# A change to a kernel

A Trainium2 kernel in raw Bass. Each change is traced through the code before it is run; then its result is given, and at the end why.

## The inputs

From the reference program:

~~~python
kernel_name = 'mk_dlrm_tower_d1_rec_r8_135d03'
~~~

The reference program's inputs, by name, type and shape:

~~~text
dense_ctx: float32 [1024, 16]
ids: int32 [1024, 50]
tbl_0: float32 [1000, 300]
tbl_1: float32 [12500, 300]
tbl_2: float32 [1000, 300]
tbl_3: float32 [1000, 300]
tbl_4: float32 [1250, 300]
tbl_5: float32 [12500, 300]
tbl_6: float32 [1250, 300]
tbl_7: float32 [1000, 300]
tbl_8: float32 [1250, 300]
tbl_9: float32 [12500, 300]
tbl_10: float32 [1000, 300]
tbl_11: float32 [12500, 300]
tbl_12: float32 [1250, 300]
tbl_13: float32 [1250, 300]
tbl_14: float32 [1250, 300]
tbl_15: float32 [1250, 300]
tbl_16: float32 [1000, 300]
tbl_17: float32 [1000, 300]
tbl_18: float32 [12500, 300]
tbl_19: float32 [1000, 300]
tbl_20: float32 [1000, 300]
tbl_21: float32 [1000, 300]
tbl_22: float32 [1250, 300]
tbl_23: float32 [1000, 300]
tbl_24: float32 [1000, 300]
tbl_25: float32 [1000, 300]
tbl_26: float32 [1250, 300]
tbl_27: float32 [1000, 300]
tbl_28: float32 [12500, 300]
tbl_29: float32 [1000, 300]
tbl_30: float32 [1000, 300]
tbl_31: float32 [1250, 300]
tbl_32: float32 [1000, 300]
tbl_33: float32 [1000, 300]
tbl_34: float32 [1000, 300]
tbl_35: float32 [1250, 300]
tbl_36: float32 [1250, 300]
tbl_37: float32 [1250, 300]
tbl_38: float32 [1000, 300]
tbl_39: float32 [1250, 300]
tbl_40: float32 [1000, 300]
tbl_41: float32 [1250, 300]
tbl_42: float32 [1250, 300]
tbl_43: float32 [1250, 300]
tbl_44: float32 [1000, 300]
tbl_45: float32 [1000, 300]
tbl_46: float32 [1250, 300]
tbl_47: float32 [1250, 300]
tbl_48: float32 [1250, 300]
tbl_49: float32 [1250, 300]
r_label_embedding: float32 [1024, 200, 300]
W_top1: float32 [216, 512]
b_top1: float32 [512]
W_top2: float32 [512, 256]
b_top2: float32 [256]
W_top3: float32 [256, 1]
L0_rec_w1: float32 [300, 8]
L0_rec_b1: float32 [8]
L0_rec_w2: float32 [8, 1]
L0_rec_w3: float32 [300, 8]
L0_rec_b3: float32 [8]
L0_rec_w4: float32 [8, 1]
L0_rec_w5: float32 [600, 300]
L0_rec_b5: float32 [300]
L0_rec_w6: float32 [300, 300]
L0_rec_b6: float32 [300]
L0_rec_w7: float32 [44850, 300]
L0_rec_b7: float32 [300]
L0_rec_w8: float32 [600, 300]
L0_rec_b8: float32 [300]
L0_rec_v: float32 [300, 4]
~~~

## The kernel

This version passes the check below. Parts that the changes do not touch are left out, as marked.

~~~python
from contextlib import ExitStack
import numpy as np
import concourse.bass as bass
from concourse import mybir
F32 = mybir.dt.float32
I32 = mybir.dt.int32
ALU = mybir.AluOpType
ACT = mybir.ActivationFunctionType
AX_X = mybir.AxisListType.X
P = 128
BATCH, FIELDS, EMB, LABELS, RANK, HIDDEN = 1024, 50, 300, 200, 4, 8
CTX, TOP1, TOP2 = 16, 512, 256
TILES = BATCH // P
PAD = float(-2 ** 32 + 1)
DISTANCES = EMB // 2
FINE = 5
# ... lines 17 to 21 left out
PHASE_ROWS = [P, P, COARSE * LEFT, 3 * THIRD]
UNITS = sum(n for _, n in PARTS)
CHUNKS = UNITS * FINE
STAGGER = PART_AT[3]
STARTS = [UNITS * (t // 2) + STAGGER * (t % 2) for t in range(TILES)]
# ... lines 27 to 32 stand in the diff
FG = 5
NFG = FIELDS // FG
HALF = 2 * FG
HALVES = NFG
SLAB = 8
SLABS = LABELS // SLAB
# ... lines 39 to 45 stand in the diff
QC, QCN = 120, 2 * EMB // 120
EC, ECN = 100, EMB // 100
ZW = LABELS + CTX
ZC, ZCN = ZW // 2, 2
M1, M2 = TOP1 // P, TOP2 // P
CONSTS, FOLD_CONSTS = 8, 6
FILLS = (FINE + 1) // 2
CHAIN = 8
# ... lines 54 to 64 stand in the diff
    return sum(u % UNITS >= at for at in PART_AT) - 1
def part_count(u):
    return u // UNITS * len(PARTS) + part_of(u)
# ... lines 68 to 76 left out
def hh_at(t):
    return t % 2 * 2 + t // 2 % 2
def gathers(t):
    return 16 * FG * (t // 2 + 1)
def wsums_before(t):
    return sum(DVE0) + (t - 1) * 2 * FIELDS if t else 0
# ... lines 83 to 88 stand in the diff
    dots = [("dots", t, h) for t in range(1, TILES) for h in range(HALVES)]
    rest = [item for t in range(1, TILES) for item in
            [("mask", t, 0), ("normalise", t, 0)] + [("wsums", t, h) for h in range(HALVES)] + [("pooled", t, 0)]]
    slabs = [("slab", t, s) for t in range(TILES) for s in range(SLABS)]
    now = c = abs_tick = normalise_at = 0
    mask_at = {}
# ... lines 95 to 101 stand in the diff
        if switch is not None and n >= switch:
            if n < switch + X_SLOTS:
                return weighed[TILES - 1, HALVES - 1]
# ... lines 105 to 110 stand in the diff
            held = bool(rest) and c > STARTS[rest[0][1]] - 8
            if now >= due and not held:
                now = max(now, ended[c - RING]) + CROSS[len(active(c))]
                begun[c] = max(ended[c - 1], now + 15)
# ... lines 115 to 120 left out
        item, at = None, 1e9
        if rest:
            item, at = rest[0], 0
# ... lines 124 to 131 left out
        slab, slab_at = None, 1e9
# ... lines 133 to 184 left out
BEFORE, ITEMS, TAIL, POOL_TICKS, LOADS, SWITCH = plan()
LABELLED = {item[1]: u for u in range(TOTAL) for item in ITEMS[u] if item[::2] == ("slab", SLABS - 1)}
BY_POOL = [(TILES - 1) * SLABS + s for s in range(1, SLABS, 3)]
# ... lines 188 to 190 left out
ROWS_BEFORE, _rows = {}, JUNK
for _item in [("dots", 0, h) for h in range(HALVES)] + BEFORE + [i for u in ITEMS for i in u] + TAIL:
    ROWS_BEFORE[_item] = _rows
# ... lines 194 to 197 left out
    turn, slot = divmod(n - SWITCH + SLOTS, END_SLOTS)
    return slot, turn + (SWITCH // SLOTS if slot < SLOTS else 1)
def schedule():
    at = {}
# ... lines 202 to 213 left out
    late = []
    tops = ("zt", "h1", "h2", "y")
    for t in range(TILES):
# ... lines 217 to 219 left out
            tick += 1
        if tick + 16 > TOTAL * FINE:
            late.append(t)
# ... lines 223 to 229 stand in the diff
            copies.setdefault(tick - 2, []).append(("f7s", of, 0))
        if name == "fill" and phase_of(of)[0] >= 2:
            copies.setdefault(tick - 2, []).append(("dup", of, n))
# ... lines 233 to 235 left out
def dlrm_tower(nc, ids, tables, labels, ctx_in, w_score, b_rep, w5, w6, b7_in, w7, w8a_in, w8b,
               v_i, v_j, top1, bias1, top2, bias2, top3, ident_in, y_out):
    with ExitStack() as ctx:
        def sb(name, shape, dt=F32):
            return ctx.enter_context(nc.sbuf_tensor(name, shape, dt))
        def ps(name, shape):
            return ctx.enter_context(nc.psum_tensor(name, shape, F32))
        def sem(name):
            return ctx.enter_context(nc.semaphore(name))
        ident = sb("ident", [P, P])
        w5_sb = sb("w5_sb", [QC + 1, QCN, EMB])
        w68 = sb("w68", [EC + 1, ECN, EMB])
        w8_sb = sb("w8_sb", [EC + 1, ECN, EMB])
        top1_sb = sb("top1_sb", [ZC, ZCN, TOP1])
        bias1_sb = sb("bias1_sb", [P, M1])
        top2_sb = sb("top2_sb", [P, M1, TOP2])
        bias2_sb = sb("bias2_sb", [P, M2])
# ... lines 253 to 255 left out
        score_u = sb("score_u", [P, 2, EMB + 1])
# ... lines 257 to 261 left out
        top, ntop, exsum, rsum, top_a, exsum_a, factor = (columns[:, i, :] for i in range(7))
        score = sb("score", [P, 2, 2, FIELDS])
        empty = sb("empty", [P, FIELDS], I32)
        ex = sb("ex", [P, 2, FIELDS])
        qa = sb("qa", [P, 2, 2, EMB])
        q = sb("q", [P, 2 * EMB])
# ... lines 268 to 274 stand in the diff
        big = sb("big", [P, 2 * ECN * P])
        small = sb("small", [P, EMB])
        qt = big[:, 0:QCN * P]
        f7t, ht = (big[:, n * ECN * P:(n + 1) * ECN * P] for n in range(2))
        ones = big[96:P, (QCN - 1) * P:2 * ECN * P]
        h1t = big[:, 0:M1 * P]
        f7s = small[:, 0:EMB]
        zt = small[0:ZC, 0:ZCN * P]
        h2t = small[:, 0:M2 * P]
# ... lines 284 to 287 left out
        at = [0]
# ... lines 289 to 293 left out
        score_w = early(HIDDEN, 2, EMB + 1)
        score_v = early(HIDDEN, 2, P)
        w6t = early(EC, ECN, EMB + 1)
        w8a = early(EC, ECN, EMB)
        b7 = early(EC + 1, ECN, EC + 1)
        junk = sb("junk", [P, JUNK, EMB])
        z = sb("z", [P, TILES, ZW])
        acc = ps("acc", [P, 3, 512])
        coarse = ps("coarse", [P, 2, 512])
        misc = ps("misc", [P, 512])
        heads = ps("heads", [P, 2, 512])
        score_consts = sem("score_consts")
        fold_consts = sem("fold_consts")
        g_consts = sem("g_consts")
        ident_loaded = sem("ident_loaded")
        consts = sem("consts")
        filled = sem("filled")
        g_ready = sem("g_ready")
        ids_loaded = sem("ids_loaded")
        first_ids = sem("first_ids")
        gathered = [[sem(f"gathered{parity}_{j}") for j in range(NFG)] for parity in range(2)]
        abs_done = sem("abs_done")
        rows_done = sem("rows_done")
        exp1_done = sem("exp1_done")
        chain = sem("chain")
        ntop_ready = sem("ntop_ready")
        exp2_done = sem("exp2_done")
        wsum_done = sem("wsum_done")
        diag_ready = sem("diag_ready")
        diag_used = sem("diag_used")
        first_sums = sem("first_sums")
        factor_ready = sem("factor_ready")
        q_ready = sem("q_ready")
        cross_ready = sem("cross_ready")
        w7_loaded = [sem(f"w7_loaded{i}") for i in range(W7_RING)]
        picked_ready = sem("picked_ready")
        coarse_ready = sem("coarse_ready")
        fine_ready = sem("fine_ready")
        chunk_ready = sem("chunk_ready")
        unit_used = sem("unit_used")
        pe_step = sem("pe_step")
        copied = sem("copied")
        out8_ready = sem("out8_ready")
        slab_loaded = [sem(f"slab_loaded{i}") for i in range(END_SLOTS)]
# ... lines 338 to 344 stand in the diff
        def row_of(t, n):
            return lab[:, n, :] if t == 1 and n < LAB_FIELDS else x[:, n, :]
        def slab_place(slot):
# ... lines 348 to 353 stand in the diff
            step = hh_at(tiles[-1]) - hh_at(tiles[0])
            return bass.AP(tensor=cols.tensor, offset=cols.offset,
                           ap=[list(cols.ap[0]), [max(step, 1) * HH, len(tiles)]]
                           + [list(dim) for dim in tail])
# ... lines 358 to 363 stand in the diff
            def copy(self, name, u, n):
                if name == "fill":
                    self.fine += 1
                elif name == "out8":
                    self.out8 += 1
# ... lines 369 to 375 stand in the diff
        def _(sp):
            sp.dma_start(ids_sb[:, 0, :], ids[0:P, :]).then_inc(first_ids, 16)
            sp.dma_start(score_w, w_score).then_inc(score_consts, 16)
            sp.dma_start(score_v, b_rep).then_inc(score_consts, 16)
            sp.dma_start(v_rows[:, 0, :], v_i).then_inc(g_consts, 16)
            sp.dma_start(v_rows[:, 1, :], v_j).then_inc(g_consts, 16)
            sp.dma_start(ident[:], ident_in).then_inc(ident_loaded, 16)
            last = ECN - 1
            for dst, src in ((w6t, w6), (w8a, w8a_in), (w8_sb[0:EC], w8b[0:EC]), (b7[0:EC], b7_in[0:EC]),
                             (w8_sb[EC:EC + 1, last, :], w8b[EC:EC + 1, last, :]),
                             (b7[EC:EC + 1, last, :], b7_in[EC:EC + 1, last, :])):
                sp.dma_start(dst, src).then_inc(fold_consts, 16)
            last = QCN - 1
            for dst, src in ((w5_sb[0:QC], w5[0:QC]), (w5_sb[QC:QC + 1, last, :], w5[QC:QC + 1, last, :]),
                             (top1_sb[:], top1), (top2_sb[:], top2), (bias1_sb[:], bias1),
                             (bias2_sb[:], bias2), (top3_sb[:], top3), (z[:, :, LABELS:ZW], ctx_in)):
                sp.dma_start(dst, src).then_inc(consts, 16)
            for kind, n in LOADS:
                if kind == "w7":
                    if n >= W7_RING:
                        sp.wait_ge(unit_used, n - W7_RING + 1)
                    sp.dma_start(w7_sb[:, n % W7_RING, :], w7[n % UNITS]).then_inc(w7_loaded[n % W7_RING], 16)
# ... lines 398 to 400 left out
                if n < SLOTS:
                    sp.wait_ge(wsum_done, wsums_before(1) + 2 * SLAB * (n + 1))
                elif SWITCH <= n < SWITCH + X_SLOTS:
                    sp.wait_ge(wsum_done, wsums_before(TILES))
                else:
                    held = n - SLOTS if n < SWITCH else n - END_SLOTS
                    if held in BY_POOL:
                        sp.wait_ge(sums_done, SLAB * (BY_POOL.index(held) + 1))
                    else:
                        sp.wait_ge(rows_done, ROWS_BEFORE["slab", held // SLABS, held % SLABS] + SLAB)
                sp.dma_start(slab_place(slot).rearrange("p k e -> p (k e)"),
                             label_rows[t, :, s * SLAB * EMB:(s + 1) * SLAB * EMB]
                             ).then_inc(slab_loaded[slot], 16)
        @block.gpsimd
        def _(pool):
# ... lines 416 to 418 left out
            def gather(t, n):
# ... lines 420 to 422 left out
                ).then_inc(gathered[t % 2][n // FG], 16)
# ... lines 424 to 426 left out
            pool.wait_ge(copied, ECN + 1)
            for n in range(LAB_FIELDS):
                gather(1, n)
            pool.wait_ge(wsum_done, sum(DVE0))
# ... lines 431 to 436 stand in the diff
                        pool.wait_ge(wsum_done, wsums_before(t - 1) + 2 * FG * (n // FG + 1))
                    gather(t, n)
            for t in (TILES - 2, TILES - 1):
                for j in range(NFG):
                    pool.wait_ge(gathered[t % 2][j], gathers(t))
            pool.wait_ge(out8_ready, TILES)
            row8 = out8[:, (TILES - 1) % OUT8, :]
            row8 = bass.AP(tensor=row8.tensor, offset=row8.offset,
                           ap=[list(row8.ap[0]), [0, SLAB], [1, EMB]])
            for n in BY_POOL:
                slot, loads = slab_slot(n)
                pool.wait_ge(slab_loaded[slot], 16 * loads)
                pool.tensor_tensor(slab_place(slot), slab_place(slot), row8, ALU.mult).then_inc(multiplied, 1)
        @block.vector
        def _(dve):
            dve.memset(ones, 1.0).then_inc(filled, 1)
            dve.memset(pads[:], PAD).then_inc(filled, 1)
            for r in range(JUNK):
                dve.memset(junk[:, r, :], 0.0).then_inc(rows_done, 1)
            dve.wait_ge(filled, 2)
            dve.wait_ge(copied, 1)
            def make_g():
                dve.wait_ge(g_consts, 32)
                dve.tensor_tensor(v_rows[:, 0, :], v_rows[:, 0, :], v_rows[:, 1, :],
                                  ALU.mult).then_inc(g_ready, 1)
                dve.wait_ge(g_ready, 1)
                dve.tensor_reduce(g_all[:], v_rows[:, 0, :].rearrange("p (n r) -> p n r", r=RANK),
                                  AX_X, ALU.add).then_inc(g_ready, 1)
            def row(count, in0, in1, out):
                dve.wait_ge(rows_done, count - JUNK + 1)
                dve.scalar_tensor_tensor(junk[:, count % JUNK, :], in0, 1.0, in1, ALU.mult, ALU.mult,
                                         accum_out=out).then_inc(rows_done, 1)
# ... lines 469 to 476 left out
            def mask(t):
                dve.wait_ge(abs_done, FIELDS * (t + 1))
# ... lines 479 to 487 left out
                dve.tensor_scalar(ntop, top, -1.0, None, ALU.mult).then_inc(ntop_ready, 1)
# ... lines 489 to 496 left out
            def weigh(t, k, n, head, part):
                if k < 4:
                    dve.tensor_scalar(part, row_of(t, n), ex[:, head, n:n + 1], None,
                                      ALU.mult).then_inc(wsum_done, 1)
                else:
                    dve.wait_ge(wsum_done, wsums_before(t) + k - 3)
                    dve.scalar_tensor_tensor(part, row_of(t, n), ex[:, head, n:n + 1], part,
                                             ALU.mult, ALU.add).then_inc(wsum_done, 1)
# ... lines 505 to 507 left out
            def pooled(t):
                dve.wait_ge(wsum_done, wsums_before(t + 1))
                dve.wait_ge(pe_step, Q_TURNED[t - 1])
                dve.tensor_tensor(q[:].rearrange("p (h e) -> p h e", h=2), qa[:, 0], qa[:, 1],
                                  ALU.add).then_inc(q_ready, 1)
                dve.wait_ge(q_ready, t + 1)
            def first_top(group, top, before):
                fields = GROUPS[group]
                lo, hi = fields[0], fields[-1] + 1
                dve.wait_ge(abs_done, hi)
# ... lines 518 to 520 left out
                dve.wait_ge(chain, before + 1)
# ... lines 522 to 524 left out
                dve.wait_ge(chain, before + 3)
                dve.tensor_reduce(top, score[:, 0, :, lo:hi], AX_X, ALU.max).then_inc(chain, 1)
                dve.wait_ge(chain, before + 4)
            def first_group():
                dve.memset(columns[:, 2:4, :], 0.0).then_inc(chain, 1)
                first_top(0, top_a, 1)
                dve.tensor_scalar(ntop, top_a, -1.0, None, ALU.mult).then_inc(ntop_ready, 1)
            def weigh_first(i):
# ... lines 533 to 536 left out
                if i < 4:
                    dve.tensor_scalar(part, x[:, n, :], ex[:, head, n:n + 1], None,
                                      ALU.mult).then_inc(wsum_done, 1)
                else:
                    dve.wait_ge(wsum_done, i - 3)
                    dve.scalar_tensor_tensor(part, x[:, n, :], ex[:, head, n:n + 1], part,
                                             ALU.mult, ALU.add).then_inc(wsum_done, 1)
            def second_group():
                first_top(1, top, 5)
                dve.tensor_tensor(top, top, top_a, ALU.max).then_inc(chain, 1)
                dve.wait_ge(chain, 10)
                dve.wait_ge(exp2_done, 2)
# ... lines 549 to 557 stand in the diff
                dve.wait_ge(chain, 11)
                dve.tensor_tensor(rsum, rsum, exsum, ALU.add).then_inc(chain, 1)
                dve.wait_ge(chain, 12)
                dve.reciprocal(rsum, rsum).then_inc(chain, 1)
                dve.wait_ge(chain, 13)
                for head in range(2):
                    dve.tensor_scalar(ex[:, head, NA:FIELDS], ex[:, head, NA:FIELDS], rsum[:, head:head + 1],
# ... lines 565 to 571 stand in the diff
                                      ALU.mult).then_inc(first_sums, 1)
                for i in range(DVE0[1]):
                    n, head = BY_DVE[1][i // 2], i % 2
                    part = sums[1 - i // 2 % 2][:, head, :]
                    if i < 2:
                        dve.tensor_scalar(part, x[:, n, :], ex[:, head, n:n + 1], None,
# ... lines 578 to 591 stand in the diff
            def cross(u):
                if begins_part(u):
                    dve.wait_ge(fine_ready, FILLS * (part_count(u) + 1))
                dve.wait_ge(coarse_ready, u + 1)
                if u >= RING:
# ... lines 597 to 603 stand in the diff
                                  fine[0:rows, part_count(u) % PLACES, :, slot * P:(slot + n) * P],
# ... lines 605 to 617 stand in the diff
                    row(ROWS_BEFORE["slab", t, s] + k, slab_place(slot)[:, k, :], row8,
                        z[:, t, s * SLAB + k:s * SLAB + k + 1])
            def take(items):
# ... lines 621 to 648 left out
        @block.tensor
        def _(pe):
            steps = Steps()
# ... lines 652 to 657 stand in the diff
                    pe.wait_ge(fine_ready, steps.fine)
                if steps.out8:
# ... lines 660 to 671 stand in the diff
                rows = PHASE_ROWS[phase]
                for m in range(2 * n, min(2 * n + 2, FINE)):
                    for t in active(u):
                        dst = misc[0:rows, (m % 2 * 2 + t % 2) * P:(m % 2 * 2 + t % 2 + 1) * P]
                        if phase < 2:
                            start = (EMB, P)[phase] - m
                            last = pe.transpose(dst, hh[:, hh_at(t), start:start + P], ident[:])
                        else:
                            last = pe.transpose(dst, dup[:, m % 2, t % 2, 0:rows], ident[:])
# ... lines 681 to 683 left out
            def turn_q(t):
                pe.wait_ge(q_ready, t + 1)
                for c in range(QCN):
                    dst = scratch(t)[0:QC, c * P:(c + 1) * P] if c < 4 else misc[0:QC, 0:P]
# ... lines 688 to 696 left out
            def turn_f7(t):
                for c in range(ECN):
                    pe.transpose(scratch(t)[0:EC, c * P:(c + 1) * P], f7s[:, c * EC:(c + 1) * EC], ident[:])
                for c in range(ECN):
                    last = pe.transpose(misc[0:EC, c * P:(c + 1) * P],
                                        hh[:, hh_at(t), c * EC:(c + 1) * EC], ident[:])
                done(last)
            def make_out8(t):
                dst = scratch(t)[:, 0:EMB]
                for c in range(ECN):
                    pe.matmul(dst, f7t[0:EC, c * P:(c + 1) * P], w8_sb[0:EC, c, :], start=c == 0, stop=False)
                for c in range(ECN):
                    rows = EC + (c == ECN - 1)
# ... lines 710 to 716 stand in the diff
                for c in range(ZCN):
                    last = pe.transpose(misc[0:ZC, c * P:(c + 1) * P], z[:, t, c * ZC:(c + 1) * ZC], ident[:])
                done(last)
            def make_h1(bank):
                for m in range(M1):
                    for c in range(ZCN):
                        last = pe.matmul(acc[:, bank, m * P:(m + 1) * P], top1_sb[:, c, m * P:(m + 1) * P],
                                         zt[:, c * P:(c + 1) * P], start=c == 0, stop=c == ZCN - 1)
                done(last)
            def make_h2():
                for m in range(M2):
                    for c in range(M1):
                        last = pe.matmul(misc[:, m * P:(m + 1) * P], top2_sb[:, c, m * P:(m + 1) * P],
                                         h1t[:, c * P:(c + 1) * P], start=c == 0, stop=c == M1 - 1)
                done(last)
            def make_y():
                for c in range(M2):
                    last = pe.matmul(misc[0:1, 0:P], top3_sb[:, c:c + 1], h2t[:, c * P:(c + 1) * P],
# ... lines 735 to 745 stand in the diff
                    turn_q(of)
                elif name == "h":
                    make_h(of)
                elif name == "f7t":
                    turn_f7(of)
                elif name == "out8":
# ... lines 752 to 757 stand in the diff
                    make_h2()
                elif name == "y":
                    make_y()
                steps.copy(name, of, n)
            pe.wait_ge(score_consts, 32)
            for head in range(2):
                last = pe.matmul(heads[:, head, 0:EMB + 1], score_v[:, head, :], score_w[:, head, :],
                                 start=True, stop=True)
            done(last)
            pe.wait_ge(fold_consts, 16 * FOLD_CONSTS)
            pe.wait_ge(filled, 2)
            for m in range(ECN):
                cols = EC + (m == ECN - 1)
                for c in range(ECN):
                    last = pe.matmul(acc[0:cols, m, 0:EMB], w6t[:, c, m * EC:m * EC + cols], w8a[:, c, :],
                                     start=c == 0, stop=m < ECN - 1 and c == ECN - 1)
            for c in range(ECN):
                rows = EC + (c == ECN - 1)
                last = pe.matmul(acc[0:EC + 1, ECN - 1, 0:EMB], b7[0:rows, c, :], w8_sb[0:rows, c, :],
# ... lines 777 to 779 left out
            pe.wait_ge(copied, steps.copied)
            for group, sums in enumerate((acc[:, 1:3], coarse)):
                for i in range(PE0[group]):
                    n, head = BY_PE[group][i // 2], i % 2
                    k = sum(PE0[:group]) + i
                    pe.wait_ge(diag_ready, k + 1)
                    pe.matmul(sums[:, head, 0:EMB], diag[:, k % DIAGS, :], x[:, n, :],
# ... lines 787 to 795 stand in the diff
                pe.wait_ge(w7_loaded[u % W7_RING], 16 * (u // W7_RING + 1))
                for m in range(FINE):
                    pe.wait_ge(chunk_ready, u * FINE + m + 1)
                    for t in tiles:
                        last = pe.matmul(acc[:, t % 3, 0:EMB],
                                         prod[0:rows, u % RING, m, t % 2 * P:(t % 2 + 1) * P],
                                         w7_sb[0:rows, u % W7_RING, m * EMB:(m + 1) * EMB],
                                         start=u == STARTS[t] and m == 0,
# ... lines 804 to 811 stand in the diff
            for name, of, n in END_BURSTS:
                burst(name, of, n, TILES % 3)
        @block.scalar
        def _(act):
            steps = Steps()
            def turned():
                steps.pe += 1
                act.wait_ge(pe_step, steps.pe)
            def copy(out, in_, func=ACT.Copy, **kw):
                act.activation(out, in_, func, **kw).then_inc(copied, 1)
# ... lines 822 to 836 stand in the diff
                slot, tiles = slots_of(u)
                start, width = ((2 * P + THIRD, LEFT), (2 * P, THIRD))[phase - 2]
                times = PHASE_ROWS[phase] // width
                for m in range(2 * n, min(2 * n + 2, FINE)):
# ... lines 841 to 843 left out
            def copy_fine(u, n):
                rows = rows_of(u)
                slot, tiles = slots_of(u)
                ms = range(2 * n, min(2 * n + 2, FINE))
                made = misc[0:rows, 0:len(ms) * 2 * P].rearrange("p (m b) -> p m b", b=2 * P)
                act.activation(fine[0:rows, part_count(u) % PLACES, ms[0]:ms[-1] + 1,
                                    slot * P:(slot + tiles) * P],
# ... lines 851 to 856 stand in the diff
                elif name == "dup":
                    repeat_fine(of, n)
                else:
                    turned()
# ... lines 861 to 865 left out
                elif name == "h":
                    copy(hh[:, hh_at(of), 0:EMB], acc[:, of % 3, 0:EMB])
                    copy(hh[:, hh_at(of), EMB:HH], acc[:, of % 3, 0:HH - EMB])
                    act.wait_ge(copied, made + 2)
                elif name == "f7t":
                    copy(f7t[0:EC, :], acc[0:EC, of % 3, 0:ECN * P])
                    copy(ht[0:EC, :], misc[0:EC, 0:ECN * P])
                elif name == "out8":
                    if of >= OUT8:
# ... lines 875 to 880 stand in the diff
                    for m in range(M1):
                        copy(h1t[:, m * P:(m + 1) * P], acc[:, bank, m * P:(m + 1) * P], ACT.Relu,
                             bias=bias1_sb[:, m:m + 1])
                elif name == "h2":
                    for m in range(M2):
                        copy(h2t[:, m * P:(m + 1) * P], misc[:, m * P:(m + 1) * P], ACT.Relu,
                             bias=bias2_sb[:, m:m + 1])
                elif name == "y":
                    if of:
                        act.wait_ge(y_stored, 16 * of)
                    copy(y_sb[:], misc[0:1, 0:P])
                    act.wait_ge(copied, made + 1)
                    act.dma_start(y_out[of * P:(of + 1) * P, :].rearrange("b o -> o b"),
                                  y_sb[:]).then_inc(y_stored, 16)
                steps.copy(name, of, n)
            def sum_abs(t, n):
                act.wait_ge(gathered[t % 2][n // FG], gathers(t))
                if FIELDS * t + n >= 2:
                    act.wait_ge(abs_done, FIELDS * t + n - 1)
                act.activation(heads[:, n % 2, 0:EMB], row_of(t, n), ACT.Abs,
                               accum_out=absum[:, t % 2, n:n + 1]).then_inc(abs_done, 1)
            def sum_rows(n):
                act.wait_ge(multiplied, n + 1)
                slot, _ = slab_slot(BY_POOL[n])
                for k in range(SLAB):
                    column = BY_POOL[n] % SLABS * SLAB + k
                    product = slab_place(slot)[:, k, :]
                    act.activation(product, product, ACT.Copy,
                                   accum_out=z[:, TILES - 1, column:column + 1]).then_inc(sums_done, 1)
            def exp_scores(t, fields=range(FIELDS)):
                act.wait_ge(rows_done, ROWS_BEFORE["dots", t, fields[-1] // FG] + HALF)
                for head in range(2):
                    scores = score[:, t % 2, head, fields[0]:fields[-1] + 1]
                    act.activation(scores, scores, ACT.Exp,
                                   bias=score_u[:, head, EMB:EMB + 1]).then_inc(exp1_done, 1)
# ... lines 916 to 921 left out
            def exp_first(group):
                act.wait_ge(ntop_ready, group + 1)
                lo, hi = GROUPS[group][0], GROUPS[group][-1] + 1
                if group:
                    act.activation(factor[:, 0:1], top_a[:, 0:1], ACT.Exp, bias=ntop[:, 0:1]).then_inc(
                        factor_ready, 1)
                    act.activation(factor[:, 1:2], top_a[:, 1:2], ACT.Exp, bias=ntop[:, 1:2]).then_inc(
                        factor_ready, 1)
                for head in range(2):
                    act.activation(ex[:, head, lo:hi], score[:, 0, head, lo:hi], ACT.Exp,
                                   bias=ntop[:, head:head + 1],
                                   accum_out=(exsum if group else exsum_a)[:, head:head + 1]
                                   ).then_inc(exp2_done, 1)
            def make_diags(group, some):
                for i in some:
                    n, head = BY_PE[group][i // 2], i % 2
                    k = sum(PE0[:group]) + i
                    if k >= DIAGS:
                        act.wait_ge(diag_used, k - DIAGS + 1)
                    act.activation(diag[:, k % DIAGS, :], ident[:], ACT.Copy,
                                   scale=ex[:, head, n:n + 1]).then_inc(diag_ready, 1)
            turned()
            copy(score_u[:], heads[:, :, 0:EMB + 1])
            act.wait_ge(copied, 1)
            def abs_group(j):
                for n in range(j * FG, (j + 1) * FG):
                    sum_abs(0, n)
            for j in range(3):
                abs_group(j)
# ... lines 951 to 955 left out
            act.wait_ge(copied, steps.copied)
            for j in range(3, NA // FG):
                abs_group(j)
            exp_scores(0, GROUPS[0])
# ... lines 960 to 972 stand in the diff
                sum_abs(1, n)
            for name, of, n in HEAD_BURSTS:
                respond(name, of, n, 0)
                if name == "qt":
# ... lines 977 to 983 stand in the diff
            for u in range(TOTAL):
                rows = rows_of(u)
                slot, n = slots_of(u)
                act.wait_ge(cross_ready, u + 1)
                for m in range(FINE):
                    chunk = prod[0:rows, u % RING, m, slot * P:(slot + n) * P]
# ... lines 990 to 997 stand in the diff
                    for name, t, i in POOL_TICKS.get(tick, ()):
                        if name == "abs":
# ... lines 1000 to 1010 left out
            act.wait_ge(y_stored, 16 * TILES)
# ... lines 1012 to 1027 left out
    row_of = lo * EMB - lo * (lo + 1) // 2 - lo - 1 + hi
# ... lines 1029 to 1080 left out
~~~

## The check

Each version is built for the chip and then run in the instruction-level simulator with its race detector on. The run must end, and the outputs must be finite and agree with the reference within bounds. A version can fail by a data race, a semaphore race, a deadlock, NaN or inf, wrong values, a read of memory that it has not written, or a refusal by the build. The simulator fills memory that was never written with NaN and refuses most reads of bytes that still belong to an earlier tile.

## Change 1, to the kernel above

~~~diff
--- before.py
+++ after.py
@@ -27,6 +27,7 @@
 ENDS = [at + UNITS for at in STARTS]
 TOTAL = ENDS[-1]
 RING = 3
+PICKED, COARSE_RING, AHEAD = 4, 4, 3
 W7_RING = 4
 PLACES = 3
 HH = 448
@@ -39,7 +40,7 @@
 SLOTS = 3
 X_SLOTS = FIELDS // SLAB
 END_SLOTS = X_SLOTS + SLOTS
-OUT8 = 3
+OUT8 = 2
 DIAGS = 5
 JUNK = 4
 LAB_FIELDS = SLOTS * SLAB
@@ -54,11 +55,12 @@
 HEAD_ABS = 2 * FG
 NA = 30
 GROUPS = [range(NA), range(NA, FIELDS)]
-BY_DVE = [range(22, NA), range(40, FIELDS)]
-BY_PE = [range(22), range(NA, 40)]
+BY_DVE = [range(22, NA), range(38, FIELDS)]
+BY_PE = [range(22), range(NA, 38)]
 DVE0 = [2 * len(fields) for fields in BY_DVE]
 PE0 = [2 * len(fields) for fields in BY_PE]
 CHAIN0 = 16
+LAST_OUT8 = (TILES - 2) % 3
 def active(u):
     return sorted((t for t in range(TILES) if STARTS[t] <= u < ENDS[t]), key=lambda t: t % 2)
 def part_of(u):
@@ -83,6 +85,7 @@
 COST = {"dots": 40, "wsums": 45, "slab": 32, "mask": 15, "normalise": 8, "pooled": 9}
 CROSS, UNIT, GATHER, LOAD_W7, LOAD_SLAB = (0, 8, 14), (0, 29, 57), 70, 20, 33
 FIRST_CROSS, GATHERED, FIRST_GATHER, PACE = 45, -230, 63, 75
+SECOND_GATHER = 20
 def plan():
     before, items, tail = [], [[] for _ in range(TOTAL)], []
     pool_ticks, loads = {}, [(0, "w7", u) for u in range(W7_RING)]
@@ -95,7 +98,7 @@
     begun, ended = {}, {-1: FIRST_CROSS, -2: 0, -3: 0}
     landed, weighed, slab_end, slab_ready, switch = {}, {}, [], {}, None
     gather_end = GATHERED
-    for t, j in [(1, j) for j in range(NFG)] + [(2, j) for j in range(LAB_FIELDS // FG)]:
+    for t, j in [(1, j) for j in range(NFG)]:
         gather_end += FIRST_GATHER
         landed[t, j] = gather_end + 20
     def slot_free(n):
@@ -105,6 +108,10 @@
             return slab_end[n - END_SLOTS]
         return slab_end[n - SLOTS] if n >= SLOTS else weighed.get((1, HALVES - 1), 1e9)
     while c < TOTAL or len(slab_end) < len(slabs):
+        if c == SECOND_GATHER and (2, 0) not in landed:
+            for j in range(LAB_FIELDS // FG):
+                gather_end = max(gather_end, now) + GATHER
+                landed[2, j] = gather_end + 25
         u, nslab, due, held = c - 1, len(slab_end), 1e9, False
         if c < TOTAL:
             due = FIRST_CROSS if c < 2 else begun[c - 2] + 0.45 * UNIT[len(active(c - 2))]
@@ -223,7 +230,12 @@
             continue
         for n, name in enumerate(tops):
             at[tick + 4 * n] = (name, t, 0)
-    end = [("f7t", TILES - 1, 0), ("out8", TILES - 1, 0)] + [(name, t, 0) for t in late for name in tops]
+    at[TOTAL * FINE - 9] = ("last_h", TILES - 1, 0)
+    at[TOTAL * FINE - 5] = ("last_f6", TILES - 1, 0)
+    end = [("last_f7", TILES - 1, 0), ("last_out8", TILES - 1, 0)]
+    end += [(name, t, 0) for t in late[:-1] for name in tops]
+    end += [(name, TILES - 1, 0) for name in ("zt", "last_h1", "last_h2", "y")]
+    assert late[-1] == TILES - 1
     copies = {}
     for tick, (name, of, n) in sorted(at.items()):
         if name == "f7t":
@@ -268,7 +280,7 @@
         hh = sb("hh", [P, 4, HH])
         fine = sb("fine", [P, PLACES, FINE, 2 * P])
         dup = sb("dup", [P, 2, 2, P])
-        picked = sb("picked", [P, RING, 2, P])
+        picked = sb("picked", [P, PICKED, 2, P])
         prod = sb("prod", [P, RING, FINE, 2 * P])
         w7_sb = sb("w7_sb", [P, W7_RING, FINE * EMB])
         out8 = sb("out8", [P, OUT8, EMB])
@@ -338,7 +350,6 @@
         y_stored = sem("y_stored")
         multiplied = sem("multiplied")
         sums_done = sem("sums_done")
-        copy_ready = sem("copy_ready")
         v_rows = prod[:].rearrange("p r m b -> p (r m b)")[:, 0:2 * CHUNKS * RANK].rearrange(
             "p (two n) -> p two n", two=2)
         label_rows = labels.rearrange("(t p) k e -> t p (k e)", p=P)
@@ -348,6 +359,9 @@
             if slot < SLOTS:
                 return lab[:, slot * SLAB:(slot + 1) * SLAB, :]
             return x[:, (slot - SLOTS) * SLAB:(slot - SLOTS + 1) * SLAB, :]
+        def coarse_place(u):
+            at = u % COARSE_RING // 2 * 2 * P
+            return coarse[:, u % 2, at:at + 2 * P]
         def hh_cols(u, start, *tail):
             tiles = active(u)
             cols = hh[:, bass.ds(hh_at(tiles[0]), 1), bass.ds(start, 1)]
@@ -358,6 +372,7 @@
         HEAD_BURSTS = [("qt", 0, 0), ("h", 0, 0)] + [("fill", 0, n) for n in range(FILLS)]
         steps_in_order = HEAD_BURSTS + [BURSTS[tick] for tick in sorted(BURSTS)] + END_BURSTS
         Q_TURNED = {t: 3 + steps_in_order.index(("qt", t, 0)) for t in range(TILES)}
+        LAST_OUT8_MADE = 3 + steps_in_order.index(("last_out8", TILES - 1, 0))
         class Steps:
             def __init__(self):
                 self.pe = self.copied = self.fine = self.out8 = 0
@@ -369,7 +384,8 @@
                 elif name == "dup":
                     self.copied += len(range(2 * n, min(2 * n + 2, FINE)))
                 else:
-                    self.copied += {"f7s": 1, "qt": 2, "h": 2, "f7t": 2, "zt": 1, "h1": M1, "h2": M2,
+                    self.copied += {"last_h": 1, "last_f6": 0, "last_f7": 1, "last_out8": 0, "last_h1": M1, "last_h2": M2,
+                                    "f7s": 1, "qt": 2, "h": 2, "f7t": 2, "zt": 1, "h1": M1, "h2": M2,
                                     "y": 1}[name]
         block = ctx.enter_context(nc.Block())
         @block.sync
@@ -431,6 +447,7 @@
             pool.wait_ge(diag_used, sum(PE0))
             for n in range(LAB_FIELDS, FIELDS):
                 gather(1, n)
+            pool.wait_ge(unit_used, SECOND_GATHER)
             for t in range(2, TILES):
                 for n in range(FIELDS):
                     if t > 2 and n % FG == 0 or t == 2 and n >= LAB_FIELDS and (n == LAB_FIELDS or n % FG == 0):
@@ -549,9 +566,6 @@
                 dve.tensor_scalar(ntop, top, -1.0, None, ALU.mult).then_inc(ntop_ready, 1)
                 dve.wait_ge(wsum_done, DVE0[0])
                 dve.tensor_tensor(qa[:, 0], qa[:, 0], qa[:, 1], ALU.add).then_inc(first_sums, 1)
-                dve.wait_ge(first_sums, 1)
-                dve.wait_ge(diag_used, PE0[0])
-                dve.tensor_tensor(qa[:, 0], qa[:, 0], acc[:, 1:3, 0:EMB], ALU.add).then_inc(first_sums, 1)
                 dve.wait_ge(exp2_done, 4)
                 dve.wait_ge(factor_ready, 2)
                 dve.tensor_tensor(rsum, exsum_a, factor, ALU.mult).then_inc(chain, 1)
@@ -565,7 +579,7 @@
                                       None, ALU.mult).then_inc(chain, 1)
                 dve.tensor_tensor(factor, factor, rsum, ALU.mult).then_inc(chain, 1)
                 dve.wait_ge(chain, 16)
-                dve.wait_ge(first_sums, 2)
+                dve.wait_ge(first_sums, 1)
                 sums = [qa[:, 1], q[:].rearrange("p (h e) -> p h e", h=2)]
                 for head in range(2):
                     dve.tensor_scalar(sums[0][:, head, :], qa[:, 0, head, :], factor[:, head:head + 1], None,
@@ -578,14 +592,20 @@
                                           ALU.mult).then_inc(wsum_done, 1)
                         continue
                     if i < 4:
-                        dve.wait_ge(first_sums, 3 + head)
+                        dve.wait_ge(first_sums, 2 + head)
                     else:
                         dve.wait_ge(wsum_done, DVE0[0] + i - 3)
                     dve.scalar_tensor_tensor(part, x[:, n, :], ex[:, head, n:n + 1], part,
                                              ALU.mult, ALU.add).then_inc(wsum_done, 1)
                 dve.wait_ge(wsum_done, sum(DVE0))
+                dve.wait_ge(diag_used, PE0[0])
+                for head in range(2):
+                    dve.scalar_tensor_tensor(sums[0][:, head, :], acc[:, 1 + head, 0:EMB],
+                                             factor[:, head:head + 1], sums[0][:, head, :],
+                                             ALU.mult, ALU.add).then_inc(first_sums, 1)
+                dve.wait_ge(first_sums, 5)
                 dve.tensor_tensor(qa[:, 0], sums[0], sums[1], ALU.add).then_inc(first_sums, 1)
-                dve.wait_ge(first_sums, 5)
+                dve.wait_ge(first_sums, 6)
                 dve.wait_ge(diag_used, sum(PE0))
                 dve.tensor_tensor(sums[1], qa[:, 0], coarse[:, :, 0:EMB], ALU.add).then_inc(q_ready, 1)
                 dve.wait_ge(q_ready, 1)
@@ -597,7 +617,7 @@
                     dve.wait_ge(unit_used, u - RING + 1)
                 rows = rows_of(u)
                 slot, n = slots_of(u)
-                window = coarse[0:rows, u % 2, slot * P:(slot + n) * P]
+                window = coarse_place(u)[0:rows, slot * P:(slot + n) * P]
                 window = bass.AP(tensor=window.tensor, offset=window.offset,
                                  ap=[list(window.ap[0]), [0, FINE], [1, n * P]])
                 dve.tensor_tensor(prod[0:rows, u % RING, :, slot * P:(slot + n) * P],
@@ -605,13 +625,12 @@
                                   window, ALU.mult).then_inc(cross_ready, 1)
             def slab(t, s):
                 row8 = out8[:, t % OUT8, :]
-                if s == 0:
+                if t == TILES - 1:
+                    row8 = acc[:, LAST_OUT8, 0:EMB]
+                    if s == 0:
+                        dve.wait_ge(pe_step, LAST_OUT8_MADE)
+                elif s == 0:
                     dve.wait_ge(out8_ready, t + 1)
-                if t == TILES - 1:
-                    if s == 0:
-                        dve.tensor_copy(heads[:, 0, 0:EMB], row8).then_inc(copy_ready, 1)
-                        dve.wait_ge(copy_ready, 1)
-                    row8 = heads[:, 0, 0:EMB]
                 slot, loads = slab_slot(t * SLABS + s)
                 dve.wait_ge(slab_loaded[slot], 16 * loads)
                 for k in range(SLAB):
@@ -652,6 +671,9 @@
             def done(ins):
                 ins.then_inc(pe_step, 1)
                 steps.pe += 1
+            def keep_busy(bank, count):
+                for _ in range(count):
+                    pe.matmul(acc[:, bank, 0:EMB], ident[:], w7_sb[:, 0, 0:EMB], start=True, stop=True)
             def after_copies():
                 pe.wait_ge(copied, steps.copied)
                 if steps.fine:
@@ -660,12 +682,12 @@
                     pe.wait_ge(out8_ready, steps.out8)
             def turn_coarse(u):
                 pe.wait_ge(picked_ready, u + 1)
-                if u >= 2:
-                    pe.wait_ge(cross_ready, u - 1)
+                if u >= COARSE_RING:
+                    pe.wait_ge(cross_ready, u - COARSE_RING + 1)
                 rows = rows_of(u)
                 for t in active(u):
-                    last = pe.transpose(coarse[0:rows, u % 2, t % 2 * P:(t % 2 + 1) * P],
-                                        picked[:, u % RING, t % 2, 0:rows], ident[:])
+                    last = pe.transpose(coarse_place(u)[0:rows, t % 2 * P:(t % 2 + 1) * P],
+                                        picked[:, u % PICKED, t % 2, 0:rows], ident[:])
                 last.then_inc(coarse_ready, 1)
             def turn_fine(u, n):
                 phase, _ = phase_of(u)
@@ -710,7 +732,43 @@
                     last = pe.matmul(dst, ht[0:rows, c * P:(c + 1) * P], w68[0:rows, c, :],
                                      start=False, stop=c == ECN - 1)
                 done(last)
+            def turn_h(t):
+                for c in range(ECN):
+                    last = pe.transpose(misc[0:EC, c * P:(c + 1) * P],
+                                        hh[:, hh_at(t), c * EC:(c + 1) * EC], ident[:])
+                done(last)
+            def make_last_f6(t):
+                for c in range(ECN):
+                    rows = EC + (c == ECN - 1)
+                    last = pe.matmul(acc[:, LAST_OUT8, 0:EMB], ht[0:rows, c * P:(c + 1) * P], w68[0:rows, c, :],
+                                     start=c == 0, stop=False)
+                done(last)
+            def turn_last_f7():
+                for c in range(ECN):
+                    last = pe.transpose(misc[0:EC, c * P:(c + 1) * P], f7s[:, c * EC:(c + 1) * EC], ident[:])
+                done(last)
+            def make_last_out8():
+                for c in range(ECN):
+                    last = pe.matmul(acc[:, LAST_OUT8, 0:EMB], f7t[0:EC, c * P:(c + 1) * P], w8_sb[0:EC, c, :],
+                                     start=False, stop=c == ECN - 1)
+                done(last)
+            def make_last_h1():
+                for m in range(M1):
+                    for c in range(ZCN):
+                        last = pe.matmul(acc[:, TILES % 3, m * P:(m + 1) * P], top1_sb[:, c, m * P:(m + 1) * P],
+                                         zt[:, c * P:(c + 1) * P], start=c == 0, stop=c == ZCN - 1)
+                    done(last)
+            def make_last_h2(before):
+                for c in range(M1):
+                    pe.wait_ge(copied, before + c + 1)
+                    for m, dst in enumerate((misc, acc[:, LAST_OUT8, :])):
+                        last = pe.matmul(dst[:, 0:P], top2_sb[:, c, m * P:(m + 1) * P], h1t[:, c * P:(c + 1) * P],
+                                         start=c == 0, stop=c == M1 - 1)
+                done(last)
             def turn_z(t):
+                if t == TILES - 1:
+                    pe.wait_ge(rows_done, ROWS_BEFORE["slab", t, SLABS - 1] - 2 * SLAB)
+                    keep_busy((TILES - 1) % 3, 8)
                 pe.wait_ge(rows_done, ROWS_BEFORE["slab", t, SLABS - 1] + SLAB)
                 if t == TILES - 1:
                     pe.wait_ge(sums_done, SLAB * len(BY_POOL))
@@ -735,11 +793,14 @@
                                      start=c == 0, stop=c == M2 - 1)
                 done(last)
             def burst(name, of, n, bank):
-                if name == "f7t":
+                if name in ("f7t", "last_f7"):
                     steps.copy("f7s", of, n)
                 if name == "fill" and phase_of(of)[0] >= 2:
                     steps.copy("dup", of, n)
-                after_copies()
+                if name == "last_h2":
+                    make_last_h2(steps.copied - M1)
+                else:
+                    after_copies()
                 if name == "fill":
                     turn_fine(of, n)
                 elif name == "qt":
@@ -752,6 +813,16 @@
                     make_out8(of)
                 elif name == "zt":
                     turn_z(of)
+                elif name == "last_h":
+                    turn_h(of)
+                elif name == "last_f6":
+                    make_last_f6(of)
+                elif name == "last_f7":
+                    turn_last_f7()
+                elif name == "last_out8":
+                    make_last_out8()
+                elif name == "last_h1":
+                    make_last_h1()
                 elif name == "h1":
                     make_h1(bank)
                 elif name == "h2":
@@ -787,9 +858,11 @@
                               start=i < 2, stop=i >= PE0[group] - 2).then_inc(diag_used, 1)
             pe.wait_ge(ident_loaded, 16)
             pe.wait_ge(consts, 16 * CONSTS)
+            pe.wait_ge(w7_loaded[0], 16)
+            keep_busy(0, 8)
             for name, of, n in HEAD_BURSTS:
                 burst(name, of, n, 0)
-            for u in range(2):
+            for u in range(AHEAD):
                 turn_coarse(u)
             for u in range(TOTAL):
                 rows, tiles = rows_of(u), active(u)
@@ -804,8 +877,8 @@
                                          stop=u == ENDS[t] - 1 and m == FINE - 1)
                     if m == FINE - 1:
                         last.then_inc(unit_used, 1)
-                    if m == 0 and u + 2 < TOTAL:
-                        turn_coarse(u + 2)
+                    if m == 0 and u + AHEAD < TOTAL:
+                        turn_coarse(u + AHEAD)
                     if u * FINE + m in BURSTS:
                         name, of, n = BURSTS[u * FINE + m]
                         burst(name, of, n, (max(t for t in range(TILES) if STARTS[t] <= u) + 1) % 3)
@@ -822,15 +895,15 @@
             def pick_window(u):
                 phase, k = phase_of(u)
                 slot, n = slots_of(u)
-                out = picked[:, u % RING, slot:slot + n, :]
+                out = picked[:, u % PICKED, slot:slot + n, :]
                 if phase < 2:
                     cols = hh_cols(u, P * phase + FINE * k + 1, [1, P])
                 else:
                     start, windows, width = ((2 * P + THIRD, COARSE, LEFT), (2 * P, 3, THIRD))[phase - 2]
                     cols = hh_cols(u, start + windows * FINE * k + 1, [FINE, windows], [1, width])
                     out = out[:, :, 0:windows * width].rearrange("p t (k n) -> p t k n", k=windows)
-                if u >= RING:
-                    act.wait_ge(coarse_ready, u - RING + 1)
+                if u >= PICKED:
+                    act.wait_ge(coarse_ready, u - PICKED + 1)
                 act.activation(out, cols, ACT.Copy).then_inc(picked_ready, 1)
             def repeat_fine(u, n):
                 phase, _ = phase_of(u)
@@ -851,6 +924,14 @@
                                made[:, :, slot * P:(slot + tiles) * P], ACT.Copy).then_inc(fine_ready, 1)
             def respond(name, of, n, bank):
                 made = steps.copied
+                if name == "last_f6":
+                    return turned()
+                if name == "last_h1":
+                    for m in range(M1):
+                        turned()
+                        copy(h1t[:, m * P:(m + 1) * P], acc[:, TILES % 3, m * P:(m + 1) * P], ACT.Relu,
+                             bias=bias1_sb[:, m:m + 1])
+                    return steps.copy(name, of, n)
                 if name == "f7s":
                     act.wait_ge(unit_used, ENDS[of])
                     copy(f7s, acc[:, of % 3, 0:EMB])
@@ -875,6 +956,16 @@
                         act.wait_ge(rows_done, ROWS_BEFORE["slab", of - OUT8, SLABS - 1] + SLAB)
                     act.activation(out8[:, of % OUT8, :], acc[:, of % 3, 0:EMB],
                                    ACT.Copy).then_inc(out8_ready, 1)
+                elif name == "last_h":
+                    copy(ht[0:EC, :], misc[0:EC, 0:ECN * P])
+                elif name == "last_f7":
+                    copy(f7t[0:EC, :], misc[0:EC, 0:ECN * P])
+                elif name == "last_out8":
+                    act.wait_ge(rows_done, ROWS_BEFORE["slab", of - OUT8, SLABS - 1] + SLAB)
+                    act.activation(out8[:, of % OUT8, :], acc[:, LAST_OUT8, 0:EMB], ACT.Copy).then_inc(out8_ready, 1)
+                elif name == "last_h2":
+                    for m, made_at in enumerate((misc, acc[:, LAST_OUT8, :])):
+                        copy(h2t[:, m * P:(m + 1) * P], made_at[:, 0:P], ACT.Relu, bias=bias2_sb[:, m:m + 1])
                 elif name == "zt":
                     copy(zt, misc[0:ZC, 0:ZCN * P])
                 elif name == "h1":
@@ -960,13 +1051,14 @@
             exp_first(0)
             act.wait_ge(ident_loaded, 16)
             act.wait_ge(exp2_done, 2)
-            late = range(NA // FG, NFG)
-            for i, j in enumerate(late):
-                make_diags(0, range(PE0[0] * i // (len(late) + 1), PE0[0] * (i + 1) // (len(late) + 1)))
+            for j, some in zip(range(NA // FG, NFG), ((0, 11), (11, 21), (21, 31), (31, 34))):
+                make_diags(0, range(*some))
                 abs_group(j)
-            make_diags(0, range(PE0[0] * len(late) // (len(late) + 1), PE0[0]))
+            make_diags(0, range(34, 38))
             exp_scores(0, GROUPS[1])
+            make_diags(0, range(38, 40))
             exp_first(1)
+            make_diags(0, range(40, PE0[0]))
             act.wait_ge(chain, 16)
             make_diags(1, range(PE0[1]))
             for n in range(HEAD_ABS // 2):
@@ -977,7 +1069,7 @@
                     for n in range(HEAD_ABS // 2, HEAD_ABS):
                         sum_abs(1, n)
                 if name == "h":
-                    for u in range(RING):
+                    for u in range(PICKED):
                         pick_window(u)
             act.wait_ge(g_ready, 2)
             act.wait_ge(consts, 16 * CONSTS)
@@ -990,8 +1082,8 @@
                     pair = u % UNITS * FINE + m
                     act.activation(chunk, chunk, ACT.Copy,
                                    scale=g_all[0:rows, pair:pair + 1]).then_inc(chunk_ready, 1)
-                    if m == 1 and u + RING < TOTAL:
-                        pick_window(u + RING)
+                    if m == 1 and u + PICKED < TOTAL:
+                        pick_window(u + PICKED)
                     tick = u * FINE + m
                     for name, of, i in COPIES.get(tick, ()):
                         respond(name, of, i, (max(t for t in range(TILES) if STARTS[t] <= u) + 1) % 3)
~~~

### Trace

1. Hunks in order.
- Constants: PICKED=4, COARSE_RING=4, AHEAD=3, OUT8 3→2. BY_DVE/BY_PE move fields 38 and 39 to DVE. LAST_OUT8=(8-2)%3=0.
- plan(): SECOND_GATHER=20; tile 2's early gather is modelled later.
- schedule(): last_h at TOTAL*FINE-9, last_f6 at -5, and a new END list.
- Buffers: `picked` gets 4 slots and `out8` 2; semaphore copy_ready is removed.
- coarse_place: bank u%2, column 0 or 256.
- LAST_OUT8_MADE and the Steps counts.
- Pool waits on unit_used 20.
- DVE: the acc 1:3 add moves after the wsums, renumbering first_sums.
- cross() and slab(): new PSUM windows.
- PE: keep_busy, turn_coarse, last_* functions, turn_z, burst, AHEAD loop.
- ACT: pick_window, respond, make_diags order, PICKED loops.

2. Space. `picked` grows by 2*128*4 = 1024 bytes per partition and `out8` shrinks by 300*4 = 1200. PSUM tensors are unchanged at 3+2+1+2 = 8 banks. Space closes.

3. Does the picked ring lose a window? ACT picks 0..3 in the head. In unit u at m==1 it issues `pick_window(u + PICKED)`, which waits `coarse_ready, u - PICKED + 1` with its own u. For window 4 that is coarse_ready>=1, so slot 0 has been transposed. A middle window, 20, waits 17, so slot 0's window 16 is finished. The last, TOTAL-1, is picked in unit TOTAL-5. PE's turn_coarse(u+3) waits picked_ready u+4, met by a pick from unit u-1. No cycle arises. The lines placing each later `h` burst (202 to 213) are left out, so its one-unit earlier use cannot be checked there.

4. Does the coarse ring overwrite live bytes? Windows 0,1,2,3 go to (bank 0, col 0), (1,0), (0,256), (1,256); window 4 returns to (0,0). turn_coarse(4) waits `cross_ready, u - COARSE_RING + 1` = 1, so cross(0) has read it. turn_coarse(20) waits 17. A bank holds 512 fp32, and 256+256 fits exactly. Bytes are ordered.

5. Do two engines now meet in a coarse bank? turn_coarse(u+3) follows unit u's first matmuls, so cross(u) is complete, but cross(u+1) may be running. Windows u+1 and u+3 share a bank, at different columns. The old wait, cross_ready>=u-1, kept the bank exclusive; the new one does not. The Trainium skill's PSUM page calls simultaneous access to one bank and quadrant a collision on hardware even at different columns. This is a real possible bank conflict. The bytes do not overlap, and the transposes start no accumulation whose bits could be lost.

6. First tile sums. BY_PE gives PE0=[44,16], and BY_DVE gives DVE0=[16,24]. first_sums: the qa add makes 1, the two head scalings 2 and 3, and `first_sums, 2 + head` matches. After wsum_done 40 and diag_used 44, two scalar_tensor_tensor instructions make 4 and 5; the combine makes 6. Each has one PSUM tensor input, acc bank 1 or 2, and an SBUF scalar and tensor, which is legal. Could PE overwrite banks 1 and 2 meanwhile? Group 1 writes coarse, keep_busy(0,8) writes bank 0, and turn_q(0) waits q_ready 1. Values hold: (PE+DVE)*factor is distributed.

7. Diags. Ranges 0–11, 11–21, 21–31, 31–34, 34–38, 38–40, 40–44 cover 44 once, in order. exp_scores comes before 38–40, but its rows come from DVE dots that need abs groups already issued. exp_first(1) feeds exp2_done 4 without needing diags 40–43. No cycle shows.

8. keep_busy. Its operands are ident (waited) and w7_sb slot 0 (`w7_loaded[0], 16`); the next load into that slot waits unit_used 4-4+1 = 1. Bank 0's earlier fold product comes before `copied`, which PE has waited for. Later start=True matmuls replace the junk. The late call uses bank 7%3 = 1, whose f7s was copied before turn_last_f7.

9. Final MLP fold. turn_h fills misc and ACT copies ht; make_last_f6 starts bank 0, tile 6's bank, after its out8 was counted. make_last_out8 adds start=False in the same bank. Intervening last_f7 transposes use misc, so bank 0's written bits survive. ht is at big columns 384–767 and f7t at 0–383; the ones row serves w68's bias chunk. A normal h1t occupies 0–511, overlapping ht; a scheduled h1 satisfies tick+16<=TOTAL*FINE, hence h1 lies at -12 or earlier, before -9. A scheduled h2 could still read h1t at -8; the lines choosing the tick are partly left out.

10. pe_step. Each of last_h, last_f6, last_f7, last_out8 makes one increment, and ACT's generic branch or `return turned()` takes one. last_h1 makes four and ACT calls turned() four times. Q_TURNED's offset 3 gives the right LAST_OUT8_MADE. Copied counts are 1,0,1,0,4,2, matching M1=4, M2=2. make_last_h2's base is steps.copied-4, so c waits for h1t chunk c. The ACT end loop (1000 to 1010), which must supply f7s, is left out.

11. last_out8 is not added to steps.out8. Can last_h2 overwrite bank 0 before ACT reads it? turn_z(7) waits `sums_done`; those sums need pool products, which need out8_ready TILES. DVE's bank reads end through rows_done. Closed. DVE and ACT may, however, read bank 0 together, because both start from pe_step.

12. make_last_h1 writes block m+1 of bank 2 while ACT may read block m: a third shared bank at disjoint columns. start clears bits, not data, and each block finishes all its c before the next, so values hold. last_h2 interleaves two sums in separate banks, misc and acc 0, which is required and correct.

13. OUT8=2: out8(t) waits for slabs of t-2; last_out8 waits for tile 5 and writes slot 1. Could ACT block while those slabs lie behind a later cross? The order is fixed by plan(), partly left out. Tile t-2 ended a full UNITS earlier, so there is slack. Tile 7's DVE slabs no longer use out8.

14. Pool's unit_used 20 comes after gather(1). Main units before 20 need tiles 0 and 1 only, so no cycle is seen.

15. Weighing. Bytes, counts and values close where printed. The riskiest access is PE writing the other half of a coarse bank during cross(u+1); its bytes are closed by `cross_ready, u - COARSE_RING + 1`. The bank sharing of steps 5, 11 and 12 is a hardware hazard that the check may count as a race, and it is the one fault in sight. It touches no common bytes in steps 5 and 12, and loses no accumulation. A pass is forecast, with B the main alternative.

Verdict before the run: it passes the check (chance of passing: 60 in 100).

### Result

The version failed with a data race.

~~~text
PsumBankConflict: PSUM bank conflict (core 0): DVE READ(coarse) and the earlier PE WRITE(coarse) both use PSUM bank 3, partitions 0-31, and nothing orders them: the earlier instruction is PE instruction #100 and engine DVE is only synchronized with PE instructions through #98.
Prior Instruction I-10201 :  PE Matmult wait:S[picked_ready]>=3 out=[dt.float32@coarse_set+256:[[1024, 128], [1, 128]]] in=[dt.float32@ident_set:[[128, 128], [1, 128]], dt.float32@picked_set+512:[[1024, 128], [1, 128]]] start_tensor_calc=True stop_tensor_calc=True is_transpose=True tile_size=(128, 128) tile_position=(0, 0)  update:S[coarse_ready]++1
Current Instruction I-2814 : DVE TensorTensor wait:S[coarse_ready]>=1 out=[dt.float32@prod_set:[[3840, 128], [256, 5], [1, 128]]] in=[dt.float32@fine_set:[[3840, 128], [256, 5], [1, 128]], dt.float32@coarse_set:[[1024, 128], [0, 5], [1, 128]]] op=AluOpType.mult  update:S[cross_ready]++1
~~~

## Trying a fix

Step 5: `picked_ready` 3 marks the transpose of window 2, at `coarse` +256, still unordered with window 0's `cross` in bank 3. Steps 11 and 12 name two like sharings. Each needs ordering or separate banks; a third window bank, from `heads`, keeps `AHEAD` at 3 without an earlier `cross` wait.

~~~diff
--- before.py
+++ after.py
@@ -28,5 +28,5 @@
 TOTAL = ENDS[-1]
 RING = 3
-PICKED, COARSE_RING, AHEAD = 4, 4, 3
+PICKED, COARSE_RING, AHEAD = 4, 3, 3
 W7_RING = 4
 PLACES = 3
@@ -361,6 +361,8 @@
             return x[:, (slot - SLOTS) * SLAB:(slot - SLOTS + 1) * SLAB, :]
         def coarse_place(u):
-            at = u % COARSE_RING // 2 * 2 * P
-            return coarse[:, u % 2, at:at + 2 * P]
+            return (coarse[:, 0, :], coarse[:, 1, :], heads[:, 0, :])[u % COARSE_RING]
+        def last_h1_place(m):
+            banks = (acc[:, TILES % 3, :], acc[:, (TILES - 1) % 3, :], coarse[:, 0, :], coarse[:, 1, :])
+            return banks[m][:, 0:P]
         def hh_cols(u, start, *tail):
             tiles = active(u)
@@ -630,5 +632,5 @@
                     if s == 0:
                         dve.wait_ge(pe_step, LAST_OUT8_MADE)
-                elif s == 0:
+                if s == 0:
                     dve.wait_ge(out8_ready, t + 1)
                 slot, loads = slab_slot(t * SLABS + s)
@@ -756,5 +758,5 @@
                 for m in range(M1):
                     for c in range(ZCN):
-                        last = pe.matmul(acc[:, TILES % 3, m * P:(m + 1) * P], top1_sb[:, c, m * P:(m + 1) * P],
+                        last = pe.matmul(last_h1_place(m), top1_sb[:, c, m * P:(m + 1) * P],
                                          zt[:, c * P:(c + 1) * P], start=c == 0, stop=c == ZCN - 1)
                     done(last)
@@ -930,5 +932,5 @@
                     for m in range(M1):
                         turned()
-                        copy(h1t[:, m * P:(m + 1) * P], acc[:, TILES % 3, m * P:(m + 1) * P], ACT.Relu,
+                        copy(h1t[:, m * P:(m + 1) * P], last_h1_place(m), ACT.Relu,
                              bias=bias1_sb[:, m:m + 1])
                     return steps.copy(name, of, n)
@@ -987,7 +989,7 @@
             def sum_abs(t, n):
                 act.wait_ge(gathered[t % 2][n // FG], gathers(t))
-                if FIELDS * t + n >= 2:
-                    act.wait_ge(abs_done, FIELDS * t + n - 1)
-                act.activation(heads[:, n % 2, 0:EMB], row_of(t, n), ACT.Abs,
+                if FIELDS * t + n >= 1:
+                    act.wait_ge(abs_done, FIELDS * t + n)
+                act.activation(heads[:, 1, 0:EMB], row_of(t, n), ACT.Abs,
                                accum_out=absum[:, t % 2, n:n + 1]).then_inc(abs_done, 1)
             def sum_rows(n):
~~~

With three banks, `turn_coarse(u + 3)` waits only for `cross(u)`, which unit u has already consumed, so no new cycle arises. The absolute sums keep `heads` bank 1, each waiting for the one before. The last tile's vector reads follow the scalar copy, and its four h1 blocks use four banks. PSUM stays at eight banks. The risk is a left-out use of `heads` bank 0 or a different fault in the left-out end loop. Chance of passing: 77 in 100.

The patched version passed the check.

The run confirms that the patched version passes the whole check; it was not run on a chip. The patch cures the fault and keeps `AHEAD` at 3. It gives up the fourth window place  and the alternation of the two `heads` banks in `sum_abs`, and tile 7's slabs now start after the scalar copy. The hunks for steps 11 and 12 were not tested alone. No fault showed from the left-out lines that the forecast named as a risk.

## Why change 1 failed

The deciding rule, from the Trainium skill's PSUM page and the message, is bank × 32-partition quadrant, not bytes. The prologue `for u in range(AHEAD)` issues three windows' transposes, and `if u >= COARSE_RING` guarded none of them. Before the change, `cross_ready, u - 1` kept each bank to one window. A chip would be harmed if the two accesses overlap in time: the page reports PSUM_COLLISION and wrong reads even at disjoint columns. That overlap was not run here.

The trace in hindsight. Step 5 found the mechanism ("Windows u+1 and u+3 share a bank, at different columns"), but only in the steady loop. The prologue, where the reported pair stands, was not traced. Step 15 then went wrong: "a hardware hazard that the check may count as a race", discounted because "It touches no common bytes". Disjoint bytes do not matter under the bank × quadrant rule that step 5 itself cited. The unordered pair was certain from the printed waits, so step 15 should have forecast a data race.

Steps 11 and 12 named two more unordered sharings, and step 15 dismissed them too. The patched version has neither. Before tile 7's first slab, DVE waits for `out8_ready, t + 1`, which comes after ACT's read of acc bank 0, and `last_h1_place(m)` gives each of the four blocks its own bank. The failing run stopped before showing whether those would be reported.

To carry over. When a PSUM ring is deepened by packing two windows into one bank, check that any two accesses by different engines to one bank × quadrant are ordered, the prologue's unguarded issues included. Disjoint columns do not make such a pair safe, whether it is a PE write and a DVE read or two reads.
